# A change to a kernel

A Trainium2 kernel in raw Bass. Each change is traced through the code before it is run; then its result is given, and at the end why.

## The inputs

From the reference program:

~~~python
kernel_name = 'mk_xattn_ffn_d1_seqx_r8_17efa5'
~~~

The reference program's inputs, by name, type and shape:

~~~text
x: float32 [32, 64, 512]
ctx_4096: float32 [32, 64, 512]
L0_xattn_Wq: float32 [64, 64]
L0_xattn_bq: float32 [64]
L0_xattn_Wk: float32 [64, 64]
L0_xattn_bk: float32 [64]
L0_xattn_Wv: float32 [64, 64]
L0_xattn_bv: float32 [64]
L0_xattn_Wo: float32 [64, 64]
L0_xattn_bo: float32 [64]
L0_ffn_qweight: int32 [64, 512]
L0_ffn_qzeros: int32 [4, 64]
L0_ffn_scales: float16 [4, 512]
L0_ffn_g_idx: int32 [512]
L0_ffn_bias: float16 [512]
~~~

## The kernel

This version passes the check below. Parts that the changes do not touch are left out, as marked.

~~~python
from contextlib import ExitStack
import concourse.bass as bass
from concourse import mybir
F32 = mybir.dt.float32
BF16 = mybir.dt.bfloat16
F16 = mybir.dt.float16
I32 = mybir.dt.int32
ALU = mybir.AluOpType
ACT = mybir.ActivationFunctionType
AX = mybir.AxisListType
P = 128
B, C, T = 32, 64, 512
H, WIN = 8, 16
HD = C // H
HH = H // 2
PAIRS = 2
NB = 2 * PAIRS
STEPS = B // NB
QB = 16
KB = 32
NU = T // QB
LEFT = WIN // 2
TP = (NU - 1) * QB + KB
OCT = 8
NQ = NU // 4
NO = NU // OCT
CELLS = OCT * NB
SLOTS = 8
GROUPS, IN_F, OUT_F = 4, 512, 512
NIB = 8
KC = IN_F // P
EPS = 1e-5
MASKED = -1e30
SUM_LAG, NORM_LAG = 2, 3
TURN_LAG, REST_LAG, VALUE_LAG, TAKE_LAG = 4, 5, 6, 7
S_BANKS = 2
ENDING = 5
WARM = 2
LAST_ON_BANK = {0: 6, 1: 7}
class Step:
    def __init__(self, i, k):
        self.i, self.k = i, k
        self.par = k % 2
    def after(self, per, event=0):
        return self.i * (2 * per) + (self.k * per + event + 1)
    def before(self, per):
        return self.i * (2 * per) + self.k * per
    def shift(self, d):
        return Step(self.i, self.k + d)
def run_steps(eng, step, ending):
    step(Step(0, 0), False, False, True, True)
    step(Step(0, 1), False, True, True, True)
    for k in range(2, STEPS - 1):
        step(Step(0, k), True, True, True, True)
    step(Step(0, STEPS - 1), True, True, True, False, range(ENDING))
    ending(Step(0, STEPS - 1), Step(0, STEPS - 2))
def lagged(s, lag, cur, done, at):
    if s >= lag:
        return [(at, s - lag)] if cur else []
    return [(at.shift(-1), s - lag + SLOTS)] if done else []
def lagged_octet(s, lag, cur, done, at):
    return [(st, k // 2) for st, k in lagged(s, lag, cur, done, at) if k % 2 == 0]
def build(nc, x, ctx_in, wq, bq, wk, bk, wv, bv, wo, bo, qweight, qzeros, scales, g_idx, bias, out):
# ... lines 64 to 66 left out
    with ExitStack() as es:
        def sb(name, shape, dt=F32):
            return es.enter_context(nc.sbuf_tensor(name, shape, dt))
        def ps(name):
            return es.enter_context(nc.psum_tensor(name, [P, 512], F32))
        def sem(name):
            return es.enter_context(nc.semaphore(name))
# ... lines 74 to 77 left out
        rstd, shift, rstd2, shift2 = (sb(name, [P, PAIRS]) for name in ("rstd", "shift", "rstd2", "shift2"))
# ... lines 79 to 86 left out
        v_parts = [sb(f"v_parts{i}", [P, 2, 2 * NU * KB], F16) for i in range(2)]
        v_diag = sb("v_diag", [P, 2, NU, H, NB, HD], F16)
        row_max = sb("row_max", [P, S_BANKS, 16], BF16)
        probs = sb("probs", [P, NU // OCT, OCT, NB, KB])
        row_sum = sb("row_sum", [P, 2, CELLS])
        half_sum = sb("half_sum", [P, CELLS, KB // 2])
        inv_sum = sb("inv_sum", [P, 2, CELLS])
        pt = sb("pt", [P, 2, 2, 4, P], F16)
        att = [sb(f"att{i}", [P, NQ, 2, 64]) for i in range(2)]
        xr_sb = sb("xr_sb", [P, PAIRS, T])
        x1s = [sb(f"x1{i}", [P, PAIRS, T]) for i in range(2)]
        stats2 = sb("stats2", [P, PAIRS, 6])
        mean_var2 = sb("mean_var2", [P, PAIRS, 2])
        minus_half = sb("minus_half", [P, PAIRS])
        gate = sb("gate", [P, 1])
        shift_i = sb("shift_i", [P, 1], I32)
        x2 = sb("x2", [P, PAIRS, T])
        x2t = sb("x2t", [P, PAIRS, 2 * KC * P], F16)
        ff16 = sb("ff16", [P, PAIRS, T], F16)
        wq_t = sb("wq_t", [P, P])
        wk_t = sb("wk_t", [P, P])
        wv_t = sb("wv_t", [P, P])
        wo_t = sb("wo_t", [P, 4, P])
        biases = sb("biases", [P, 5])
        bq_sb, bk_sb, bo_sb, bv_sb = biases[:, 0:1], biases[:, 1:2], biases[:, 2:3], biases[:, 3:5]
# ... lines 112 to 123 left out
        def carve(n, dt):
            taken[0] += 2 * n
            return scratch[:, taken[0] - 2 * n:taken[0]].bitcast(dt)
        part_i, part_f = carve(4, I32), carve(4, F32)
        col_i, col_f = carve(P, I32), carve(P, F32)
        ahead, before, beyond = carve(KB, F32), carve(KB, F32), carve(KB, F32)
# ... lines 130 to 133 left out
        s_pair = es.enter_context(nc.psum_tensor("ps_s", [P, 2, 512], F32))
        t_pair = es.enter_context(nc.psum_tensor("ps_t", [P, 2, 512], F32))
        ps_s = [s_pair[:, i, :] for i in range(S_BANKS)]
        ps_t = [t_pair[:, i, :] for i in range(2)]
        ps_o = es.enter_context(nc.psum_tensor("ps_o", [P, 2, 512], F32))
# ... lines 139 to 160 left out
        xr_in = sem("xr_in")
# ... lines 162 to 166 left out
        x1_stats = sem("x1_stats")
# ... lines 168 to 197 left out
        valued = sem("valued")
        att_ready = sem("att_ready")
        wo_done = sem("wo_done")
        x1_ready = sem("x1_ready")
        x2_ready = sem("x2_ready")
        ft_main = sem("ft_main")
        ft_done = sem("ft_done")
        ft_out = sem("ft_out")
        ff_done = sem("ff_done")
        ff_out = sem("ff_out")
        ff_biased = sem("ff_biased")
        out_ready = sem("out_ready")
        last_var = sem("last_var")
        last_rstd = sem("last_rstd")
        N_FFN_LOADS = 3
        N_BIAS_LOADS = 4
        N_LATE_LOADS = 2
        SPREAD = 16 * H
        K_SPREAD = 16 * 2 * PAIRS
        def x_row(at, view):
            if isinstance(at.i, int):
                return view[2 * at.i + at.k]
            return view[bass.ds(at.i * 2 + at.k, 1), :, :, :].rearrange("n p q t -> (n p) q t")
        def bank_of_probs(k):
            return probs[:, k // 2, 4 * (k % 2):4 * (k % 2) + 4, :, :].rearrange("p u b w -> p (u b w)")
        def q_bank(at, pr):
            return ps_o[:, 0, :] if at.k == 0 and pr == 1 else ps_m[0][:, :]
        def k_bank(at, pr):
            return ps_o[:, 1, :] if at.k == 0 and pr == 1 else ps_m[1][:, :]
        def bias_halves(eng, tile, vector):
            for b in range(2):
                eng.dma_start(tile[b * C:(b + 1) * C, :], vector.rearrange("(h c) -> c h", c=HD).unsqueeze(2),
                              allow_slow_non_contiguous=True).then_inc(biases_in, 16)
        def spread_k(eng, at, pr):
            eng.wait_ge(k_rest, at.after(2, pr))
            if at.k < 2:
                eng.wait_ge(k_zeroed, at.k + 1)
            else:
                eng.wait_ge(scored, at.shift(-1).before(8))
            for b in range(2):
                rows = slice(b * C, (b + 1) * C)
                eng.dma_start(k_diag[at.par][rows, pr, b, :, LEFT:LEFT + T], k_parts[rows, :, pr, :]
                              ).then_inc(k_spread, 16)
        def zeros_of_q(half):
            return q_diag[:, half, :, :, :].rearrange("p u h t -> p (u h t)").bitcast(F32)
        def zeros_of_k(par):
            return k_diag[par][:, :, :, :, :].rearrange("p q b a t -> p (q b a t)").bitcast(F32)
        def is_last(at):
            return at.k == STEPS - 1
        def turn_bank(at, q):
            return (ps_s if is_last(at) and q >= 6 else ps_t)[q % 2]
        def value_banks(at, o):
            return t_pair if is_last(at) and o == NO - 1 else ps_o
        def pt_of(at, q):
            if is_last(at) and q >= 6:
                return xn[:, q % 2, :].bitcast(F16).rearrange("p (a u c) -> p a u c", a=2, c=P)
            return pt[:, q % 2, :, :, :]
        def out_bank(at, pr):
            return (ps_s if is_last(at) else ps_m)[pr]
        def x1_of(at, pr):
            return (x_sb if is_last(at) else x1s[at.par])[:, pr, :]
        def x2_of(at, pr):
            return v_parts[1 - at.par][:, pr, 0:2 * T].bitcast(F32) if is_last(at) else x2[:, pr, :]
        def x2t_of(at, pr):
            return c_sb[:, pr, :].bitcast(F16) if is_last(at) else x2t[:, pr, :]
        def ff_of(at, pr):
            return k32[:, pr * T // 2:(pr + 1) * T // 2].bitcast(F16) if is_last(at) else ff16[:, pr, :]
        def of_head(at, o, h):
            rows = slice(h * NB * HD, (h + 1) * NB * HD)
            return (att[at.par][rows, 2 * o:2 * o + 2, :, :].rearrange("p q f (u t) -> p (q f u) t", t=QB),
                    value_banks(at, o)[rows, :, :].rearrange("p q (a h t) -> p (q a) h t", h=HH, t=QB)[:, :, h, :])
        block = es.enter_context(nc.Block())
        @block.sync
        def _(sp):
            def load_x(at):
                if at.k > 0:
                    sp.wait_ge(xn_ready, at.before(2))
                sp.dma_start(x_sb[:, :, :], x_row(at, x_v)).then_inc(x_in, 16)
            def load_c(at):
                if at.k > 0:
                    sp.wait_ge(k_done, at.before(2))
                    sp.wait_ge(v_done, at.before(2))
                sp.dma_start(c_sb[:, :, :], x_row(at, ctx_v)).then_inc(c_in, 16)
            def load_residual(at):
                if at.k > 0:
                    sp.wait_ge(x1_ready, at.before(2))
                sp.dma_start(xr_sb[:, :, :], x_row(at, x_v)).then_inc(xr_in, 16)
            def store(at, pr):
                sp.wait_ge(out_ready, at.after(2, pr))
                sp.dma_start(x_row(at, out_v)[:, pr, :], x1_of(at, pr)).then_inc(stored[pr], 16)
            def spread_q(at, half):
                sp.wait_ge(q_rest, at.after(2, 1))
                if at.k == 0:
                    sp.wait_ge(q_zeroed[half], 1)
                else:
                    sp.wait_ge(scored, at.shift(-1).after(8, 4 * half + 3))
                for h in range(H):
                    sp.dma_start(q_diag[h:P:H, half, :, h, :],
                                 q_parts[h:P:H, half, :, :, :].rearrange("p q a (u t) -> p (q a u) t", t=QB)
                                 ).then_inc(q_spread[half], 16)
            def step(at, done2, done, cur, nxt):
                more = at.k + 2 < STEPS
                for s in range(SLOTS):
# ... lines 301 to 315 left out
            def twice(w):
                return w.unsqueeze(0).broadcast_to([2, C, w.shape[1]])
# ... lines 318 to 337 left out
            load_c(Step(0, 1))
            sp.dma_start(bo_sb, twice(bo.unsqueeze(1))).then_inc(late_in, 16)
            sp.dma_start(bias_sb[:, :], bias.unsqueeze(0).broadcast_to([P, OUT_F])).then_inc(late_in, 16)
            for k in range(STEPS):
# ... lines 342 to 345 left out
            for pr in range(PAIRS):
                sp.wait_ge(stored[pr], 16 * STEPS)
        @block.gpsimd
        def _(pool):
# ... lines 350 to 356 left out
            def root(at, mv, var_done, rs, sh, rs_done):
                pool.wait_ge(var_done, at.after(4, 3))
                pool.tensor_tensor(rs[:, :], mv[:, :, 1], minus_half[:, :], ALU.pow).then_inc(rs_done, 1)
                pool.wait_ge(rs_done, at.after(2, 0))
                pool.tensor_tensor(sh[:, :], mv[:, :, 0], rs[:, :], ALU.mult).then_inc(rs_done, 1)
            def rest_of_q(at, pr):
                pool.wait_ge(q_out, at.after(2, pr))
                pool.tensor_tensor(q_parts[:, :, pr, 1, :], q32[:, :].rearrange("p (f t) -> p f t", f=2),
                                   q_parts[:, :, pr, 0, :], ALU.subtract).then_inc(q_rest, 1)
            def rest_of_k(at, pr):
                pool.wait_ge(k_out, at.after(2, pr))
                pool.tensor_tensor(k_parts[:, 1, pr, :], k32[:, :], k_parts[:, 0, pr, :],
                                   ALU.subtract).then_inc(k_rest, 1)
            def outputs(at, pr):
                if at.k == 0 and pr == 0:
                    pool.wait_ge(late_in, 16 * N_LATE_LOADS)
                pool.wait_ge(ff_out, at.after(2, pr))
                pool.tensor_tensor(ff_of(at, pr), ff_of(at, pr), bias_sb[:, :], ALU.add).then_inc(ff_biased, 1)
                pool.wait_ge(ff_biased, at.after(2, pr))
                pool.tensor_tensor(x1_of(at, pr), x1_of(at, pr), ff_of(at, pr), ALU.add).then_inc(out_ready, 1)
            def half_sums(at, o):
                pool.wait_ge(exped, at.after(8, 2 * o + 1))
                if at.k > 0 or o > 0:
                    pool.wait_ge(summed, at.before(NO) + o)
                src = probs[:, o, :, :, :].rearrange("p u b w -> p (u b) w")
                pool.tensor_tensor(half_sum[:, :, :], src[:, :, 0:KB // 2], src[:, :, KB // 2:KB],
                                   ALU.add).then_inc(halved, 1)
            def normalise(at, o):
                pool.wait_ge(inverted, at.after(NO, o))
                src = probs[:, o, :, :, :].rearrange("p u b w -> p (u b) w")
                pool.tensor_tensor(src, src, inv_sum[:, o % 2, :].unsqueeze(2).broadcast_to([P, CELLS, KB]),
                                   ALU.mult).then_inc(normed, 1)
            def step(at, done2, done, cur, nxt, slots=range(SLOTS)):
                for s in slots:
                    if cur and not done and s == 2:
                        root(at.shift(1), mean_var, x_var, rstd, shift, x_rstd)
                    if cur and s == 6 and at.k + 2 < STEPS:
                        root(at.shift(2), mean_var, x_var, rstd, shift, x_rstd)
                    for st, o in lagged_octet(s, SUM_LAG, cur, done, at):
                        half_sums(st, o)
                    for st, o in lagged_octet(s, NORM_LAG, cur, done, at):
                        normalise(st, o)
                    if done2 and s == (6 if nxt else 4):
                        outputs(at.shift(-2), 0)
                        outputs(at.shift(-2), 1)
                    if done and s == 7:
                        root(at.shift(-1), mean_var2, x1_var, rstd2, shift2, x1_rstd)
                    if nxt and s in (3, 4):
                        rest_of_q(at.shift(1), s - 3)
                    if nxt and s in (4, 5):
                        rest_of_k(at.shift(1), s - 4)
            def root_of_last(pr):
                pool.wait_ge(last_var, 3 * (pr + 1))
                one = slice(pr, pr + 1)
                pool.tensor_tensor(rstd2[:, one], mean_var2[:, pr, 1:2], minus_half[:, one], ALU.pow).then_inc(last_rstd, 1)
                pool.wait_ge(last_rstd, 2 * pr + 1)
                pool.tensor_tensor(shift2[:, one], mean_var2[:, pr, 0:1], rstd2[:, one], ALU.mult).then_inc(last_rstd, 1)
            def ending(last, prev):
                normalise(last, 1)
                half_sums(last, 2)
                normalise(last, 2)
                half_sums(last, 3)
                normalise(last, 3)
                root(prev, mean_var2, x1_var, rstd2, shift2, x1_rstd)
                pool.wait_ge(x2_ready, prev.after(2, 1))
                root_of_last(0)
                root_of_last(1)
# ... lines 424 to 429 left out
        def _(act):
            def normed_rows(pr, src, dst, rs, sh, ready):
                act.activation(dst, src, ACT.Identity, scale=rs[:, pr:pr + 1],
                               bias=sh[:, pr:pr + 1]).then_inc(ready, 1)
            def norm_x(at):
                act.wait_ge(x_rstd, at.after(2, 1))
                act.wait_ge(q_done, at.before(2))
                for pr in range(PAIRS):
                    normed_rows(pr, x_sb[:, pr, :], xn[:, pr, :], rstd, shift, xn_ready)
            def norm_x1(at, pr):
                if is_last(at):
                    act.wait_ge(last_rstd, 2 * (pr + 1))
                    act.wait_ge(v_diag_ready, at.shift(-1).after(2, 1))
                else:
                    act.wait_ge(x1_rstd, at.after(2, 1))
                    if at.k > 0:
                        act.wait_ge(ft_done, at.shift(-1).after(2, pr))
                normed_rows(pr, x1_of(at, pr), x2_of(at, pr), rstd2, shift2, x2_ready)
            def lay_out(tile, n, rows, b):
                return act.activation(tile[rows, b * C:(b + 1) * C], w_rows[rows, n, :], ACT.Copy)
# ... lines 450 to 459 left out
            def weight_turned(n, tile):
                act.wait_ge(w_turned, n + 1)
                src, dst = (ps_s + ps_t)[n][:, 0:P], tile[:, :]
                if n < 2:
                    src = src.rearrange("p (b h c) -> p b h c", b=2, c=HD)
                    dst = dst.rearrange("p (b c h) -> p b h c", b=2, c=HD)
                act.activation(dst, src, ACT.Copy).then_inc(wt_copied, 1)
# ... lines 467 to 474 left out
            def q_taken_out(at, pr):
                act.wait_ge(q_done, at.after(2, pr))
                if at.k == 0:
                    act.activation(q_parts[:, :, pr, 0, :], q_bank(at, pr).rearrange("p (f t) -> p f t", f=2),
                                   ACT.Identity, bias=bq_sb[:, 0:1]).then_inc(q_out, 1)
                    return
                act.wait_ge(q_rest, at.before(2) + pr)
                if at.k > 0 and pr == 0:
                    for half in range(2):
                        act.wait_ge(q_spread[half], at.before(SPREAD))
                act.activation(q32[:, :], ps_m[0][:, :], ACT.Identity, bias=bq_sb[:, 0:1])
                act.activation(q_parts[:, :, pr, 0, :], ps_m[0][:, :].rearrange("p (f t) -> p f t", f=2), ACT.Identity,
                               bias=bq_sb[:, 0:1]).then_inc(q_out, 1)
            def k_taken_out(at, pr):
                act.wait_ge(k_done, at.after(2, pr))
                if at.k == 0:
                    act.activation(k_parts[:, 0, pr, :], k_bank(at, pr), ACT.Identity,
                                   bias=bk_sb[:, 0:1]).then_inc(k_out, 1)
                    return
                act.wait_ge(k_rest, at.before(2) + pr)
                act.activation(k32[:, :], ps_m[1][:, :], ACT.Identity, bias=bk_sb[:, 0:1])
                if at.k > 0 and pr == 0:
                    act.wait_ge(k_spread, at.before(K_SPREAD))
                act.activation(k_parts[:, 0, pr, :], ps_m[1][:, :], ACT.Identity,
                               bias=bk_sb[:, 0:1]).then_inc(k_out, 1)
            def v_half_out(at, half):
                act.wait_ge(v_done, at.after(2, half))
                act.wait_ge(vt_ready, at.before(2))
                act.activation(v_pairs[:, 0, LEFT:LEFT + T, half], ps_m[half][:, :], ACT.Identity,
                               bias=bv_sb[:, half:half + 1]).then_inc(v_out, 1)
            def exp_bank(at, k):
                act.wait_ge(shifted, at.after(8, k))
                if at.k > 0:
                    act.wait_ge(turned, at.shift(-1).after(8, 2 * (k // 2) + 1))
                act.activation(bank_of_probs(k),
                               ps_s[k % S_BANKS][:, :], ACT.Exp, scale=float(HD) ** -0.5).then_inc(exped, 1)
            def window_bank(at, k):
                act.wait_ge(exped, at.after(8, k))
                act.activation(ps_s[k % S_BANKS][:, :].rearrange("p (c w) -> p c w", w=KB),
                               window[:, :].unsqueeze(1).broadcast_to([P, 16, KB]),
                               ACT.Copy).then_inc(windowed, 1)
            def main_of_probs(at, q):
                act.wait_ge(turned, at.after(8, q))
                if (at.k > 0 or q >= 2) and not (is_last(at) and q >= 6):
                    act.wait_ge(valued, at.before(8) + q - 1)
                act.activation(pt_of(at, q)[:, 0, :, :],
                               turn_bank(at, q)[:, :].rearrange("p (u c) -> p u c", c=P), ACT.Copy).then_inc(p_main, 1)
            def take_out(at, o):
                act.wait_ge(valued, at.after(8, 2 * o + 1))
                if o == 0 and at.k > 1:
                    act.wait_ge(wo_done, at.shift(-1).before(2))
                for h in range(HH):
                    op = act.activation(*of_head(at, o, h), ACT.Copy)
                op.then_inc(att_ready, 1)
            def main_of_x2t(at, pr):
                act.wait_ge(ft_done, at.after(2, pr))
                if at.k > 0 and not is_last(at):
                    act.wait_ge(ff_done, at.shift(-1).after(2, pr))
                act.activation(x2t_of(at, pr)[:, 0:T], out_bank(at, pr)[:, :], ACT.Copy).then_inc(ft_main, 1)
            def ffn_out(at, pr):
                act.wait_ge(ff_done, at.after(2, pr))
                if is_last(at):
                    act.wait_ge(k_rest, at.after(2, 1))
                elif at.k > 0:
                    act.wait_ge(out_ready, at.shift(-1).after(2, pr))
                act.activation(ff_of(at, pr), out_bank(at, pr)[:, :], ACT.Copy).then_inc(ff_out, 1)
            def step(at, done2, done, cur, nxt, slots=range(SLOTS)):
                for s in slots:
                    if done2 and s == 1:
# ... lines 544 to 556 left out
                        exp_bank(at, s)
                    for st, o in lagged_octet(s, TAKE_LAG, cur, done, at):
                        take_out(st, o)
                    for st, q in lagged(s, TURN_LAG, cur, done, at):
                        main_of_probs(st, q)
                    if cur:
                        window_bank(at, s)
                    if done and s == 7:
                        norm_x1(at.shift(-1), 0)
                        norm_x1(at.shift(-1), 1)
            def ending(last, prev):
                exp_bank(last, 5)
                take_out(prev, 3)
                main_of_probs(last, 1)
                window_bank(last, 5)
                exp_bank(last, 6)
                main_of_probs(last, 2)
                exp_bank(last, 7)
                main_of_probs(last, 3)
                take_out(last, 0)
                main_of_probs(last, 4)
                take_out(last, 1)
                main_of_probs(last, 5)
                main_of_probs(last, 6)
                main_of_probs(last, 7)
                norm_x1(prev, 0)
                norm_x1(prev, 1)
                take_out(last, 2)
                main_of_x2t(prev, 0)
                main_of_x2t(prev, 1)
                take_out(last, 3)
                norm_x1(last, 0)
                ffn_out(prev, 0)
                main_of_x2t(last, 0)
                norm_x1(last, 1)
                ffn_out(prev, 1)
                main_of_x2t(last, 1)
                ffn_out(last, 0)
                ffn_out(last, 1)
            act.wait_ge(biases_in, 16 * N_BIAS_LOADS)
            for pr in range(PAIRS):
                q_taken_out(Step(0, 0), pr)
            weight_turned(2, wv_t)
# ... lines 600 to 620 left out
        def _(dve):
            counts = {}
            def in_order(signal, *instructions):
                for instruction in instructions:
                    counts[signal.name] = counts.get(signal.name, 0) + 1
                    instruction.then_inc(signal, 1)
                dve.wait_ge(signal, counts[signal.name])
            def statistics(pr, src, st, stats_done):
                dve.bn_stats(st[:, pr, :], src[:, pr, :]).then_inc(stats_done, 1)
            def aggregate(at, st, stats_done, mv, var_done):
                dve.wait_ge(stats_done, at.after(2, 1))
                if at.k == 0:
                    dve.wait_ge(warmed, 1)
                dve.memset(gate[:, :], 0.0)
                for pr in range(PAIRS):
                    dve.bn_aggr(mv[:, pr, :], st[:, pr, :]).then_inc(var_done, 1)
                dve.wait_ge(var_done, at.after(4, 1))
                dve.tensor_scalar(mv[:, :, 0], mv[:, :, 0], -1.0, None, ALU.mult).then_inc(var_done, 1)
                dve.tensor_scalar(mv[:, :, 1], mv[:, :, 1], EPS, None, ALU.add).then_inc(var_done, 1)
            def moments_x(at):
                dve.wait_ge(x_in, at.before(16) + 16)
                for pr in range(PAIRS):
                    statistics(pr, x_sb, stats, x_stats)
                aggregate(at, stats, x_stats, mean_var, x_var)
            def rest_of_first_q(pr):
                dve.wait_ge(q_out, pr + 1)
                dve.scalar_tensor_tensor(q_parts[:, :, pr, 1, :],
                                         q_bank(Step(0, 0), pr).rearrange("p (f t) -> p f t", f=2), bq_sb[:, 0:1],
                                         q_parts[:, :, pr, 0, :], ALU.add, ALU.subtract).then_inc(q_rest, 1)
            def rest_of_first_k(pr):
                dve.wait_ge(k_out, pr + 1)
                dve.scalar_tensor_tensor(k_parts[:, 1, pr, :], k_bank(Step(0, 0), pr), bk_sb[:, 0:1],
                                         k_parts[:, 0, pr, :], ALU.add, ALU.subtract).then_inc(k_rest, 1)
            def rest_of_v(at, half):
                dve.wait_ge(v_out, at.after(2, half))
                dve.scalar_tensor_tensor(v_pairs[:, 1, LEFT:LEFT + T, half], ps_m[half][:, :],
                                         bv_sb[:, half:half + 1], v_pairs[:, 0, LEFT:LEFT + T, half],
                                         ALU.add, ALU.subtract).then_inc(v_rest, 1)
            def turn_v(at, part):
                dve.wait_ge(v_rest if part else v_out, at.after(2, 1))
                keys = v_pairs[:, part, :, :].rearrange("p t e -> p (t e)").bitcast(I32)
                src = bass.AP(keys.tensor, keys.offset, [keys.ap[0], [QB, NU], [1, KB]])
                dst = v_parts[at.par][:, part, :].bitcast(I32).rearrange("p (u c) -> p u c", c=KB)
                dve.transpose(dst, src).then_inc(vt_ready, 1)
            def v_diagonals(at, part, batches):
                if batches[0] == 0:
                    dve.wait_ge(vt_ready, at.after(2, 1))
                    dve.wait_ge(valued, at.before(8) - (4 if part == 0 and at.k else 0))
                blocks = slice(part * NU // 2, (part + 1) * NU // 2)
                src = v_parts[at.par][:, :, :].rearrange("p a (u h c) -> p a u h c", h=H, c=HD)[:, :, blocks]
                for b in batches:
                    op = dve.tensor_scalar(v_diag[:, :, blocks, :, b, :], src, batch_of_row[:, b:b + 1], None, ALU.mult)
                if batches[-1] == NB - 1:
                    op.then_inc(v_diag_ready, 1)
            def maxima(at, k):
                dve.wait_ge(scored, at.after(8, k))
                dve.tensor_reduce(row_max[:, k % S_BANKS, :],
                                  ps_s[k % S_BANKS][:, :].rearrange("p (c w) -> p c w", w=KB),
                                  AX.X, ALU.max).then_inc(maxed, 1)
            def invert(at, o):
                dve.wait_ge(halved, at.after(NO, o))
                dve.tensor_reduce(row_sum[:, o % 2, :], half_sum[:, :, :], AX.X, ALU.add).then_inc(summed, 1)
                dve.wait_ge(summed, at.after(NO, o))
                if at.k > 0 or o >= 2:
                    dve.wait_ge(normed, at.before(NO) + o - 1)
                dve.reciprocal(inv_sum[:, o % 2, :], row_sum[:, o % 2, :]).then_inc(inverted, 1)
            def rest_of_probs(at, q):
                dve.wait_ge(p_main, at.after(8, q))
                dve.tensor_tensor(pt_of(at, q)[:, 1, :, :], turn_bank(at, q)[:, :].rearrange("p (u c) -> p u c", c=P),
                                  pt_of(at, q)[:, 0, :, :], ALU.subtract).then_inc(p_rest, 1)
            def residual(at, pr):
                if at.k == 0 and pr == 0:
                    dve.wait_ge(late_in, 16 * N_LATE_LOADS)
                if pr == 0:
                    dve.wait_ge(xr_in, at.before(16) + 16)
                dve.wait_ge(wo_done, at.after(2, pr))
                if not is_last(at):
                    if at.k > 1:
                        dve.wait_ge(stored[pr], at.shift(-1).before(16))
                dve.scalar_tensor_tensor(x1_of(at, pr), out_bank(at, pr)[:, :], bo_sb[:, 0:1], xr_sb[:, pr, :],
                                         ALU.add, ALU.add).then_inc(x1_ready, 1)
            def moments_x1(at, pr):
                dve.wait_ge(x1_ready, at.after(2, pr))
                statistics(pr, x1s[at.par], stats2, x1_stats)
                if pr == PAIRS - 1:
                    aggregate(at, stats2, x1_stats, mean_var2, x1_var)
            def rest_of_x2t(at, pr):
                dve.wait_ge(ft_main, at.after(2, pr))
                dve.tensor_tensor(x2t_of(at, pr)[:, T:2 * T], out_bank(at, pr)[:, :], x2t_of(at, pr)[:, 0:T],
                                  ALU.subtract).then_inc(ft_out, 1)
            def outputs(at, pr):
                if at.k == STEPS - 2 and pr == 0:
                    dve.wait_ge(out_ready, at.before(2))
                dve.wait_ge(ff_out, at.after(2, pr))
                dve.tensor_tensor(ff_of(at, pr), ff_of(at, pr), bias_sb[:, :], ALU.add).then_inc(ff_biased, 1)
                dve.wait_ge(ff_biased, at.after(2, pr))
                dve.tensor_tensor(x1_of(at, pr), x1_of(at, pr), ff_of(at, pr), ALU.add).then_inc(out_ready, 1)
            def group_tables():
                dve.wait_ge(ffn_in, 16 * N_FFN_LOADS)
                zi = z_i[0:GROUPS, :].rearrange("g (w j) -> g w j", j=NIB)
                g, neg = g_f[0:GROUPS, :], gneg_f[0:GROUPS, :]
                in_order(tables, *(dve.tensor_scalar(zi[:, :, j], z_in[0:GROUPS, :], 4 * j, 15,
                                                     ALU.logical_shift_right, ALU.bitwise_and)
                                   for j in range(NIB)),
# ... lines 725 to 731 left out
            def dequantise(c):
                if c == 0:
                    dve.wait_ge(words_in, 16 * KC)
                in_order(dequant, dve.tensor_tensor(words[c], words[c],
                                                    shift_i[:, 0:1].broadcast_to([P, OUT_F]),
                                                    ALU.logical_shift_right))
                in_order(dequant, dve.tensor_scalar(words[c], words[c], 15, None, ALU.bitwise_and))
                dve.wait_ge(spread, 2 * c + 1)
                in_order(dequant, dve.tensor_tensor(lev_h, words[c], ps_t[c % 2][:, :], ALU.subtract))
                dve.wait_ge(spread, 2 * c + 2)
                in_order(dequant, dve.tensor_tensor(w_ffn[:, c, :], lev_h, ps_o[:, c % 2, :], ALU.mult))
            def step(at, done2, done, cur, nxt, slots=range(SLOTS)):
                for s in slots:
                    if cur:
# ... lines 746 to 762 left out
                        turn_v(at, 1)
                    if cur and s in (2, 4):
                        v_diagonals(at, 0, range(s - 2, s))
                    if done and s in (6, 7):
                        residual(at.shift(-1), s - 6)
                        moments_x1(at.shift(-1), s - 6)
                    if nxt and s == 7:
                        turn_v(at.shift(1), 0)
                    for st, o in lagged_octet(s, SUM_LAG, cur, done, at):
                        invert(st, o)
                    for st, q in lagged(s, REST_LAG, cur, done, at):
                        rest_of_probs(st, q)
            def moments_of_last(last, prev, pr):
                dve.wait_ge(x1_ready, last.after(2, pr))
                dve.bn_stats(stats2[:, pr, :], x1_of(last, pr)).then_inc(x1_stats, 1)
                dve.wait_ge(x1_stats, last.after(2, pr))
                dve.wait_ge(x1_rstd, prev.after(2, 1))
                dve.memset(gate[:, :], 0.0)
                dve.bn_aggr(mean_var2[:, pr, :], stats2[:, pr, :]).then_inc(last_var, 1)
                dve.wait_ge(last_var, 3 * pr + 1)
                dve.tensor_scalar(mean_var2[:, pr, 0:1], mean_var2[:, pr, 0:1], -1.0, None, ALU.mult).then_inc(last_var, 1)
                dve.tensor_scalar(mean_var2[:, pr, 1:2], mean_var2[:, pr, 1:2], EPS, None, ALU.add).then_inc(last_var, 1)
            def ending(last, prev):
                maxima(last, 5)
                rest_of_probs(last, 0)
                v_diagonals(last, 1, range(0, 2))
                maxima(last, 6)
                rest_of_probs(last, 1)
                invert(last, 2)
                residual(prev, 0)
                v_diagonals(last, 1, range(2, 3))
                maxima(last, 7)
                rest_of_probs(last, 2)
                moments_x1(prev, 0)
                invert(last, 3)
                rest_of_probs(last, 3)
                residual(prev, 1)
                moments_x1(prev, 1)
                rest_of_probs(last, 4)
                v_diagonals(last, 1, range(3, 4))
                rest_of_probs(last, 5)
                rest_of_probs(last, 6)
                rest_of_probs(last, 7)
                rest_of_x2t(prev, 0)
                rest_of_x2t(prev, 1)
                for pr in range(PAIRS):
                    residual(last, pr)
                    moments_of_last(last, prev, pr)
                rest_of_x2t(last, 0)
                outputs(prev, 0)
                rest_of_x2t(last, 1)
                outputs(prev, 1)
                outputs(last, 0)
                outputs(last, 1)
            first = Step(0, 0)
            dve.wait_ge(iotas, 2)
            in_order(consts, dve.tensor_scalar(part_i[:, 1:2], part_i[:, 0:1], QB - 1, None, ALU.bitwise_and),
                     dve.tensor_scalar(part_i[:, 2:3], part_i[:, 0:1], 3, H - 1, ALU.logical_shift_right,
                                       ALU.bitwise_and),
                     dve.tensor_scalar(part_i[:, 3:4], part_i[:, 0:1], 5, None, ALU.logical_shift_right),
# ... lines 823 to 851 left out
        def _(pe):
            def turn_weight(bank, n, tile):
                return pe.transpose(bank[:, n * P:(n + 1) * P], tile, ident[:, :])
            def idle_products():
                pe.matmul(ps_o[:, 0, :].rearrange("p (n c) -> p n c", c=P), ident[:, :],
                          ident[:, :].unsqueeze(1).broadcast_to([P, 4, P]), start=True, stop=True)
            def turn_first(n, tile):
                pe.wait_ge(laid, n + 1)
                turn_weight((ps_s + ps_t)[n], 0, tile).then_inc(w_turned, 1)
            pe.wait_ge(ident_ready, 1)
            for _ in range(WARM):
# ... lines 863 to 866 left out
            def spread_groups(c):
# ... lines 868 to 878 left out
                if c > 1:
                    pe.wait_ge(dequant, 4 * c - 4)
                pe.matmul(ps_o[:, c % 2, :], hot, s_h[0:GROUPS, :], start=True, stop=True).then_inc(spread, 1)
            def bank_free(at, pr):
                if at.k > 0:
                    pe.wait_ge(v_rest, at.shift(-1).after(2, pr))
                if at.k > 2:
                    pe.wait_ge(ff_out, at.shift(-3).after(2, pr))
            def project_q(at, pr):
                pe.wait_ge(xn_ready, at.after(2, pr))
                if pr == 0:
                    bank_free(at, 0)
                elif at.k > 0:
                    pe.wait_ge(q_out, at.after(2, 0))
                pe.matmul(q_bank(at, pr), wq_t[:, :], xn[:, pr, :], start=True, stop=True).then_inc(q_done, 1)
            def project_k(at, pr):
                if pr == 0:
                    pe.wait_ge(c_in, at.before(16) + 16)
                    bank_free(at, 1)
                elif at.k > 0:
                    pe.wait_ge(k_out, at.after(2, 0))
                pe.matmul(k_bank(at, pr), wk_t[:, :], c_sb[:, pr, :], start=True, stop=True).then_inc(k_done, 1)
            def project_v(at, half):
                if at.k > 0:
                    pe.wait_ge(k_out if half else q_out, at.after(2, 1))
                else:
                    pe.wait_ge(k_rest if half else q_rest, 1)
                for pr in range(PAIRS):
                    last = pe.matmul(ps_m[half][pr * 64:pr * 64 + 64, :], wv_t[:, half * 64:half * 64 + 64],
                                     c_sb[:, pr, :], start=True, stop=True)
                last.then_inc(v_done, 1)
            def scores(at, k):
                bank = ps_s[k % S_BANKS]
                if k == 0:
                    pe.wait_ge(k_spread, at.before(K_SPREAD) + K_SPREAD)
                if k in (0, 4):
                    pe.wait_ge(q_spread[k // 4], at.before(SPREAD) + SPREAD)
                if k >= S_BANKS:
                    pe.wait_ge(windowed, at.after(8, k - S_BANKS))
                elif at.k > 0:
                    pe.wait_ge(windowed, at.shift(-1).after(8, LAST_ON_BANK[k]))
                for u in range(4):
                    blk = 4 * k + u
                    for pr in range(PAIRS):
                        cell = (u * PAIRS + pr) * 2 * KB
                        for qp, kp in ((0, 0), (0, 1), (1, 0)):
                            last = pe.matmul(bank[:, cell:cell + 2 * KB].rearrange("p (b w) -> p b w", b=2),
                                             q_diag[:, k // 4, (pr * 2 + qp) * NU // 2 + blk % (NU // 2), :, :]
                                             .rearrange("p h t -> p (h t)"),
                                             k_diag[at.par][:, pr, :, kp, blk * QB:blk * QB + KB],
                                             start=False, stop=False, skip_group_check=True)
                last.then_inc(scored, 1)
            def shift_scores(at, k):
                pe.wait_ge(maxed, at.after(8, k))
                pe.matmul(ps_s[k % S_BANKS][:, :].rearrange("p (c w) -> p c w", w=KB), minus_ident[:, :],
                          row_max[:, k % S_BANKS, :].unsqueeze(2).broadcast_to([P, 16, KB]),
                          start=False, stop=True, skip_group_check=True).then_inc(shifted, 1)
            def turn_probs(at, q):
                pe.wait_ge(normed, at.after(NO, q // 2))
                if is_last(at) and q >= 6:
                    pe.wait_ge(exped, at.after(8, q))
                elif at.k > 0 or q >= 2:
                    pe.wait_ge(p_rest, at.before(8) + q - 1)
                else:
                    pe.wait_ge(dequant, 4 * KC - 1 - 4 * (1 - q))
                for j in range(4):
                    last = pe.transpose(turn_bank(at, q)[:, j * P:(j + 1) * P],
                                        probs[:, q // 2, 4 * (q % 2) + j, :, :].rearrange("p b w -> p (b w)"),
                                        ident[:, :])
                last.then_inc(turned, 1)
            def values(at, q):
                if q in (0, NQ // 2):
                    pe.wait_ge(v_diag_ready, at.after(2, q // (NQ // 2)))
                pe.wait_ge(p_rest, at.after(8, q))
                if (at.k > 0 or q >= 2) and not (is_last(at) and q >= 6):
                    pe.wait_ge(att_ready, at.before(NO) + q // 2)
                elif q == 0:
                    pe.wait_ge(dequant, 4 * KC)
                for half in range(2):
                    for j in range(4):
                        cell = (half * 4 + j) * 64
                        terms = ((0, 0), (0, 1), (1, 0))
                        for n, (vp, pp) in enumerate(terms):
                            last = pe.matmul(value_banks(at, q // 2)[:, q % 2, cell:cell + 64],
                                             v_diag[:, vp, 4 * q + j, half * HH:(half + 1) * HH, :, :]
                                             .rearrange("p h b c -> p (h b c)"),
                                             pt_of(at, q)[:, pp, j, half * 64:half * 64 + 64],
                                             start=n == 0, stop=n == len(terms) - 1)
                last.then_inc(valued, 1)
            def project_out(at, pr, nxt, quads=range(NQ)):
                pe.wait_ge(att_ready, at.after(NO, quads[-1] // 2))
                if is_last(at):
                    pe.wait_ge(p_rest, at.after(8, 6 + pr))
                elif nxt:
                    pe.wait_ge(v_rest, at.shift(2).after(2, pr))
                else:
                    pe.wait_ge(ff_out, at.shift(-1).after(2, pr))
                some = slice(quads[0], quads[-1] + 1)
                for half in range(2):
                    last = pe.matmul(out_bank(at, pr)[:, quads[0] * 64:(quads[-1] + 1) * 64], wo_t[:, 2 * pr + half, :],
                                     att[at.par][:, some, half, :], start=half == 0, stop=half == 1)
                if quads[-1] == NQ - 1:
                    last.then_inc(wo_done, 1)
            def turn_x2(at, pr):
                pe.wait_ge(x2_ready, at.after(2, pr))
                for c in range(KC):
                    last = pe.transpose(out_bank(at, pr)[:, c * P:(c + 1) * P], x2_of(at, pr)[:, c * P:(c + 1) * P], ident[:, :])
                last.then_inc(ft_done, 1)
            def feed_forward(at, pr):
                pe.wait_ge(ft_out, at.after(2, pr))
                for n in range(2 * KC):
                    last = pe.matmul(out_bank(at, pr)[:, :], x2t_of(at, pr)[:, n * P:(n + 1) * P], w_ffn[:, n % KC, :],
                                     start=n == 0, stop=n == 2 * KC - 1)
                last.then_inc(ff_done, 1)
            def step(at, done2, done, cur, nxt, slots=range(SLOTS)):
                for s in slots:
                    if cur and not done and s in (1, 2):
# ... lines 996 to 1011 left out
                    if nxt and s in (2, 3):
                        project_q(at.shift(1), s - 2)
                    if nxt and s in (3, 4):
                        project_k(at.shift(1), s - 3)
                    if nxt and s in (4, 5):
                        project_v(at.shift(1), s - 4)
                    if done and s in (5, 6):
                        project_out(at.shift(-1), s - 5, nxt)
            def ending(last, prev):
                values(prev, 7)
                shift_scores(last, 5)
                turn_probs(last, 1)
                scores(last, 6)
                project_out(prev, 0, False)
                project_out(prev, 1, False)
                values(last, 0)
                shift_scores(last, 6)
                turn_probs(last, 2)
                scores(last, 7)
                values(last, 1)
                shift_scores(last, 7)
                turn_probs(last, 3)
                values(last, 2)
                turn_probs(last, 4)
                values(last, 3)
                turn_probs(last, 5)
                turn_probs(last, 6)
                turn_probs(last, 7)
                values(last, 4)
                values(last, 5)
                turn_x2(prev, 0)
                turn_x2(prev, 1)
                values(last, 6)
                values(last, 7)
                for pr in range(PAIRS):
                    project_out(last, pr, False, range(0, 6))
                    project_out(last, pr, False, range(6, NQ))
                feed_forward(prev, 0)
                turn_x2(last, 0)
                feed_forward(prev, 1)
                turn_x2(last, 1)
                feed_forward(last, 0)
                feed_forward(last, 1)
            first = Step(0, 0)
            pe.wait_ge(wt_copied, 2)
            for pr in range(PAIRS):
                project_q(first, pr)
            turn_first(2, wv_in)
            for pr in range(PAIRS):
# ... lines 1061 to 1077 left out
_INS = ['x', 'ctx_4096', 'L0_xattn_Wq', 'L0_xattn_bq', 'L0_xattn_Wk', 'L0_xattn_bk', 'L0_xattn_Wv', 'L0_xattn_bv',
        'L0_xattn_Wo', 'L0_xattn_bo', 'L0_ffn_qweight', 'L0_ffn_qzeros', 'L0_ffn_scales', 'L0_ffn_g_idx',
        'L0_ffn_bias']
def kernel(**inputs):
# ... lines 1082 to 1087 left out
    for name in _INS:
        a = _np.ascontiguousarray(inputs[name])
        arrays[f"in_{name}"] = a
        args.append(nc.dram_tensor(f"in_{name}", a.shape, _mybir.dt.from_np(a.dtype), kind="ExternalInput").ap())
    result = nc.dram_tensor("result", (B, C, T), F32, kind="ExternalOutput").ap()
# ... lines 1093 to 1096 left out
~~~

## The check

Each version is built for the chip and then run in the instruction-level simulator with its race detector on. The run must end, and the outputs must be finite and agree with the reference within bounds. A version can fail by a data race, a semaphore race, a deadlock, NaN or inf, wrong values, a read of memory that it has not written, or a refusal by the build. The simulator fills memory that was never written with NaN and refuses most reads of bytes that still belong to an earlier tile.

## Change 1, to the kernel above

~~~diff
--- before.py
+++ after.py
@@ -37,6 +37,7 @@
 ENDING = 5
 WARM = 2
 LAST_ON_BANK = {0: 6, 1: 7}
+LAST_PARTS = (slice(0, 6 * 64), slice(6 * 64, T))
 class Step:
     def __init__(self, i, k):
         self.i, self.k = i, k
@@ -96,6 +97,7 @@
         xr_sb = sb("xr_sb", [P, PAIRS, T])
         x1s = [sb(f"x1{i}", [P, PAIRS, T]) for i in range(2)]
         stats2 = sb("stats2", [P, PAIRS, 6])
+        last_stats = sb("last_stats", [P, PAIRS, 2, 6])
         mean_var2 = sb("mean_var2", [P, PAIRS, 2])
         minus_half = sb("minus_half", [P, PAIRS])
         gate = sb("gate", [P, 1])
@@ -207,6 +209,9 @@
         ff_out = sem("ff_out")
         ff_biased = sem("ff_biased")
         out_ready = sem("out_ready")
+        last_out = sem("last_out")
+        last_x1 = sem("last_x1")
+        last_moments = sem("last_moments")
         last_var = sem("last_var")
         last_rstd = sem("last_rstd")
         N_FFN_LOADS = 3
@@ -396,7 +401,7 @@
                         half_sums(st, o)
                     for st, o in lagged_octet(s, NORM_LAG, cur, done, at):
                         normalise(st, o)
-                    if done2 and s == (6 if nxt else 4):
+                    if done2 and nxt and s == 6:
                         outputs(at.shift(-2), 0)
                         outputs(at.shift(-2), 1)
                     if done and s == 7:
@@ -566,25 +571,25 @@
                         norm_x1(at.shift(-1), 1)
             def ending(last, prev):
                 exp_bank(last, 5)
+                window_bank(last, 5)
                 take_out(prev, 3)
                 main_of_probs(last, 1)
-                window_bank(last, 5)
                 exp_bank(last, 6)
                 main_of_probs(last, 2)
                 exp_bank(last, 7)
+                take_out(last, 0)
                 main_of_probs(last, 3)
-                take_out(last, 0)
                 main_of_probs(last, 4)
                 take_out(last, 1)
                 main_of_probs(last, 5)
                 main_of_probs(last, 6)
                 main_of_probs(last, 7)
                 norm_x1(prev, 0)
+                take_out(last, 2)
                 norm_x1(prev, 1)
-                take_out(last, 2)
                 main_of_x2t(prev, 0)
+                take_out(last, 3)
                 main_of_x2t(prev, 1)
-                take_out(last, 3)
                 norm_x1(last, 0)
                 ffn_out(prev, 0)
                 main_of_x2t(last, 0)
@@ -709,7 +714,7 @@
                 dve.tensor_tensor(x2t_of(at, pr)[:, T:2 * T], out_bank(at, pr)[:, :], x2t_of(at, pr)[:, 0:T],
                                   ALU.subtract).then_inc(ft_out, 1)
             def outputs(at, pr):
-                if at.k == STEPS - 2 and pr == 0:
+                if at.k == STEPS - 3 and pr == 0:
                     dve.wait_ge(out_ready, at.before(2))
                 dve.wait_ge(ff_out, at.after(2, pr))
                 dve.tensor_tensor(ff_of(at, pr), ff_of(at, pr), bias_sb[:, :], ALU.add).then_inc(ff_biased, 1)
@@ -772,13 +777,20 @@
                         invert(st, o)
                     for st, q in lagged(s, REST_LAG, cur, done, at):
                         rest_of_probs(st, q)
-            def moments_of_last(last, prev, pr):
-                dve.wait_ge(x1_ready, last.after(2, pr))
-                dve.bn_stats(stats2[:, pr, :], x1_of(last, pr)).then_inc(x1_stats, 1)
-                dve.wait_ge(x1_stats, last.after(2, pr))
+            def residual_of_last(last, pr, part):
+                cols = LAST_PARTS[part]
+                if pr == 0 and part == 0:
+                    dve.wait_ge(xr_in, last.before(16) + 16)
+                dve.wait_ge(last_out, 2 * part + pr + 1)
+                dve.scalar_tensor_tensor(x1_of(last, pr)[:, cols], out_bank(last, pr)[:, cols], bo_sb[:, 0:1],
+                                         xr_sb[:, pr, cols], ALU.add, ALU.add).then_inc(last_x1, 1)
+                dve.wait_ge(last_x1, 2 * part + pr + 1)
+                dve.bn_stats(last_stats[:, pr, part, :], x1_of(last, pr)[:, cols]).then_inc(last_moments, 1)
+            def moments_of_last(prev, pr):
+                dve.wait_ge(last_moments, 3 + pr)
                 dve.wait_ge(x1_rstd, prev.after(2, 1))
                 dve.memset(gate[:, :], 0.0)
-                dve.bn_aggr(mean_var2[:, pr, :], stats2[:, pr, :]).then_inc(last_var, 1)
+                dve.bn_aggr(mean_var2[:, pr, :], last_stats[:, pr, :, :].rearrange("p a s -> p (a s)")).then_inc(last_var, 1)
                 dve.wait_ge(last_var, 3 * pr + 1)
                 dve.tensor_scalar(mean_var2[:, pr, 0:1], mean_var2[:, pr, 0:1], -1.0, None, ALU.mult).then_inc(last_var, 1)
                 dve.tensor_scalar(mean_var2[:, pr, 1:2], mean_var2[:, pr, 1:2], EPS, None, ALU.add).then_inc(last_var, 1)
@@ -789,25 +801,28 @@
                 maxima(last, 6)
                 rest_of_probs(last, 1)
                 invert(last, 2)
-                residual(prev, 0)
-                v_diagonals(last, 1, range(2, 3))
                 maxima(last, 7)
                 rest_of_probs(last, 2)
-                moments_x1(prev, 0)
+                v_diagonals(last, 1, range(2, NB))
                 invert(last, 3)
                 rest_of_probs(last, 3)
+                residual(prev, 0)
+                moments_x1(prev, 0)
+                rest_of_probs(last, 4)
                 residual(prev, 1)
                 moments_x1(prev, 1)
-                rest_of_probs(last, 4)
-                v_diagonals(last, 1, range(3, 4))
                 rest_of_probs(last, 5)
                 rest_of_probs(last, 6)
                 rest_of_probs(last, 7)
+                outputs(prev.shift(-1), 0)
                 rest_of_x2t(prev, 0)
+                outputs(prev.shift(-1), 1)
+                for part in range(2):
+                    for pr in range(PAIRS):
+                        residual_of_last(last, pr, part)
+                        if part == 1:
+                            moments_of_last(prev, pr)
                 rest_of_x2t(prev, 1)
-                for pr in range(PAIRS):
-                    residual(last, pr)
-                    moments_of_last(last, prev, pr)
                 rest_of_x2t(last, 0)
                 outputs(prev, 0)
                 rest_of_x2t(last, 1)
@@ -977,8 +992,7 @@
                 for half in range(2):
                     last = pe.matmul(out_bank(at, pr)[:, quads[0] * 64:(quads[-1] + 1) * 64], wo_t[:, 2 * pr + half, :],
                                      att[at.par][:, some, half, :], start=half == 0, stop=half == 1)
-                if quads[-1] == NQ - 1:
-                    last.then_inc(wo_done, 1)
+                last.then_inc(last_out if is_last(at) else wo_done, 1)
             def turn_x2(at, pr):
                 pe.wait_ge(x2_ready, at.after(2, pr))
                 for c in range(KC):
@@ -1022,17 +1036,17 @@
                 shift_scores(last, 5)
                 turn_probs(last, 1)
                 scores(last, 6)
-                project_out(prev, 0, False)
-                project_out(prev, 1, False)
                 values(last, 0)
                 shift_scores(last, 6)
                 turn_probs(last, 2)
                 scores(last, 7)
                 values(last, 1)
                 shift_scores(last, 7)
+                project_out(prev, 0, False)
                 turn_probs(last, 3)
                 values(last, 2)
                 turn_probs(last, 4)
+                project_out(prev, 1, False)
                 values(last, 3)
                 turn_probs(last, 5)
                 turn_probs(last, 6)
@@ -1040,12 +1054,12 @@
                 values(last, 4)
                 values(last, 5)
                 turn_x2(prev, 0)
-                turn_x2(prev, 1)
                 values(last, 6)
                 values(last, 7)
-                for pr in range(PAIRS):
-                    project_out(last, pr, False, range(0, 6))
-                    project_out(last, pr, False, range(6, NQ))
+                for quads in (range(0, 6), range(6, NQ)):
+                    for pr in range(PAIRS):
+                        project_out(last, pr, False, quads)
+                turn_x2(prev, 1)
                 feed_forward(prev, 0)
                 turn_x2(last, 0)
                 feed_forward(prev, 1)
~~~

### Trace

1. Hunks in order.
 - `LAST_PARTS`: column slices 0:384 and 384:512.
 - `last_stats` [P, 2, 2, 6]: 96 bytes per partition.
 - Semaphores `last_out`, `last_x1`, `last_moments`.
 - Pool `step`: `outputs` runs only under `nxt`, so the step 5 outputs leave Pool.
 - ACT `ending`: `window_bank(last, 5)`, several `take_out` calls and `norm_x1(prev, 1)` move.
 - DVE `outputs`: the gate becomes `STEPS - 3`.
 - DVE: `residual_of_last` works on (pr, part) and `moments_of_last` on pr, touching `ps_s[pr]`, `x_sb`, `xr_sb` and `last_stats`.
 - DVE `ending`: reordered, gains `outputs(prev.shift(-1), ·)`.
 - PE `project_out`: increments `last_out` on every call for the last step, and `wo_done` otherwise.
 - PE `ending`: `project_out(prev)` moves later, the last projection goes part by part, and `turn_x2(prev, 1)` comes after it.

2. Constants: STEPS = 8, so last is step 7 and prev is step 6. NU = 32, NQ = 8, NO = 4. `is_last` gives `out_bank(last, pr)` = `ps_s[pr]`, a single 2 KiB bank of 512 fp32, and `x1_of(last, pr)` = `x_sb[:, pr, :]`.

3. Do the step 5 outputs mix semaphore owners? Pool runs `outputs(at.shift(-2))` for k = 2..6, that is steps 0..4, giving `out_ready` 10 and `ff_biased` 10. DVE reaches `outputs(Step 5, 0)` and waits `out_ready` ≥ `at.before(2)` = 10 before its first increment. The following wait, `ff_biased` ≥ 11, can then be met only by DVE's own increment. `bias_sb` was covered for DVE by the `late_in` wait in `residual` at k = 0. Counts agree.

4. Do readers of step 5's output still get it? `ffn_out(prev, pr)` waits `out_ready` ≥ 11 + pr before overwriting `ff16`. DVE issues both outputs before anything that needs `ffn_out(prev)`. `x1s[1]` belongs to step 5, step 6 writes `x1s[0]`, and step 7 uses `x_sb`. SP's placement of `store` and `load_residual` is in left-out lines of `step`. The printed `load_residual(7)` needs `x1_ready` 14, which DVE produces before `outputs(5)`, so either order of store 5 and that load can proceed. The relative place of `load_residual(6)` cannot be seen and is not judged.

5. Do the removed increments starve a waiter? `wo_done` now ends at 14. Its printed waits are `take_out` at step 7, needing `Step 6.before(2)` = 12, and `residual` up to step 6, needing 14. `x1_ready` also ends at 14, and `load_residual(7)` needs exactly 14. `x1_stats` ends at 14, which `aggregate` for step 6 asks for. None is short.

6. Do the new counts match? PE order is (part 0, pr 0), (0, 1), (1, 0), (1, 1), so `last_out` is 1, 2, 3, 4. DVE waits `2 * part + pr + 1`, the same sequence. `last_x1` and `last_moments` follow the same loop on DVE. `moments_of_last(prev, 0)` waits `last_moments` 3 and pr 1 waits 4, by when both parts of that pr are finished. `last_var` runs 1..3 then 4..6, matching `root_of_last`, which waits 3 and 6.

7. Are the statistics legal and initialised? `bn_stats` writes six values into `last_stats[:, pr, part, :]`, and `bn_aggr` reads the contiguous twelve after both were signalled. Parts have 384 and 128 elements, so aggregation must weigh by count. The Trainium skill does not say how `bn_aggr` weighs unequal parts, so this point stays a modest uncertainty for the values.

8. Is there a cycle in the endings?
 - ACT `take_out(last, 0)` waits `values(last, 1)`, which PE issues before `project_out(prev, 0)` and `turn_probs(3)`. `values(last, 1)` needs `rest_of_probs(1)`, which follows `main_of_probs(1)`, already issued by ACT.
 - `project_out(prev, 0)` needs `att_ready` 28 from `take_out(prev, 3)` and step 5's `ff_out` 11; neither depends on later DVE work in the ending.
 - `values(2)` needs `att_ready` 29, from `take_out(last, 0)`.
 - `residual(prev, 1)` needs `wo_done` 14, which follows `turn_probs(4)`; that needs `normed` from `invert(2)`, issued earlier on DVE.
 - `values(4)` needs `att_ready` 30, from `take_out(last, 1)`, before `main_of_probs(5)`.
 - `take_out(last, 3)` needs `values(7)`, which follows `turn_x2(prev, 0)`; that needs `norm_x1(prev, 0)`, already passed on ACT.
 - `norm_x1(last, 0)` needs `last_var` 3, hence `last_out` 3, issued before any PE wait on it.
 The printed order drains.

9. Is `ps_s[pr]` free at the first projection? `project_out(last, pr, ..., range(0, 6))` waits `p_rest` ≥ 56 + 6 + pr + 1, so DVE's read of the turned probabilities in `ps_s[pr]` is finished, and ACT's `p_main` read precedes that. Start is safe.

10. Is the second projection ordered after DVE's read of the first part? Sequence on bank `ps_s[0]`:
 - PE part 0 writes columns 0:384 and raises `last_out` to 1.
 - DVE `residual_of_last(last, 0, 0)` waits `last_out` ≥ 1 and reads `out_bank(last, pr)[:, cols]`, columns 0:384.
 - PE goes to pr 1 part 0, then `project_out(last, 0, False, range(6, NQ))` writes columns 384:512 of `ps_s[0]`.
 The waits of that last call are `att_ready` ≥ 28 + 4 = 32 and `p_rest` ≥ 63. Neither is raised by the residual. In the version before, the increment came only `if quads[-1] == NQ - 1`, so DVE started after both parts.

11. Could `att_ready` 32 carry the order indirectly? It comes from `take_out(last, 3)`, which waits `valued` 64. On ACT before it stand `norm_x1(prev, 1)` and `main_of_x2t(prev, 0)`. The latter waits `ft_done` and step 5's `ff_done`, not `ft_out` or any later DVE result. The latest DVE events on the path are `rest_of_probs(7)`, awaited by `values(7)`, and `moments_x1(prev, 1)` through Pool's root. All precede `residual_of_last`. `last_x1` is awaited by DVE alone. Nothing makes the PE write wait for the DVE read, nor the read for the later write.

12. Does the disjointness of columns excuse it? The Trainium skill's PSUM page says that TensorE writing and VectorE reading one bank and 32-partition quadrant at once is a `PSUM_COLLISION`, disjoint columns included, and that ordering must be by bank × quadrant. Both accesses here cover all 128 partitions of one bank, so all four quadrants coincide. The same holds for `ps_s[1]`: DVE's part 0 read after `last_out` 2 against PE's part 1 write.

13. Does the `start=half == 0` of part 1 damage part 0? It clears the written bits of the bank, not its data, and part 0's group is already closed. Values in columns 0:384 survive, so the defect is one of concurrency and not of accumulation.

14. Do the later users of these banks behave? `turn_x2(last, pr)` waits `x2_ready`, which passes through `last_rstd` and `last_var` from DVE after both parts were read. `turn_x2(prev, 1)` and `feed_forward(prev, ·)` use `ps_m` and wait on `x2_ready` and `ft_out`. These are ordered by bank.

15. Weighing: the counts, buffers and endings hold on the printed lines, with unequal `bn_aggr` parts and SP's left-out order as smaller doubts. The fault ranked first is the unordered DVE read of `ps_s[pr][:, 0:384]` against the PE write of `ps_s[pr][:, 384:512]`. A detector that goes by bank is expected to report it; one that goes by bytes alone would let it through. The forecast is a data race of the PSUM bank kind.

Verdict before the run: it fails with a data race (chance of passing: 30 in 100).

### Result

The version failed with a data race.

~~~text
PsumBankConflict: PSUM bank conflict (core 0): DVE READ(ps_s) and the earlier PE WRITE(ps_s) both use PSUM bank 0, partitions 0-31, and nothing orders them: the earlier instruction is PE instruction #3658 and engine DVE is only synchronized with PE instructions through #3654.
Prior Instruction I-6964 :  PE Matmult out=[dt.float32@ps_s_set+384:[[1024, 128], [1, 128]]] in=[dt.float32@att1_set+832:[[1024, 128], [128, 2], [1, 64]], dt.float32@wo_t_set+128:[[512, 128], [1, 128]]] start_tensor_calc=False stop_tensor_calc=True tile_size=(128, 128) tile_position=(0, 0)  update:S[last_out]++1
Current Instruction I-2681 : DVE TensorScalarPtr wait:S[last_out]>=1 out=[dt.float32@x_sb_set:[[1024, 128], [1, 384]]] in=[dt.float32@ps_s_set:[[1024, 128], [1, 384]], dt.float32@biases_set+2:[[5, 128], [1, 1]], dt.float32@xr_sb_set:[[1024, 128], [1, 384]]] op0=AluOpType.add reverse0=False op1=AluOpType.add reverse1=False apply_transpose=False is_tensor_scalar_addr=False is_scalar_tensor_tensor=True is_tensor_tensor_scan=False negate_second_output=False  update:S[last_x1]++1
~~~

## Trying a fix

Steps 10 to 12 found it. The message pairs the earlier write at `ps_s_set+384` with DVE's `ps_s_set` read, released by `last_out` 1. PE must await that bank's first `last_x1` before its second part, which keeps the split; `ps_s[1]` needs the same.

~~~diff
--- before.py
+++ after.py
@@ -985,4 +985,6 @@
                 if is_last(at):
                     pe.wait_ge(p_rest, at.after(8, 6 + pr))
+                    if quads[0] > 0:
+                        pe.wait_ge(last_x1, pr + 1)
                 elif nxt:
                     pe.wait_ge(v_rest, at.shift(2).after(2, pr))
~~~

`last_x1` reaches 1 and 2 when the two part 0 reads complete, so each later write follows its bank's read. DVE reaches those reads after `rest_of_x2t(prev, 0)`, whose PE input is issued before the projections, so no cycle appears. Counts 3 and 4 come from work that follows the waits. Left are SP's left-out order and the twelve-value `bn_aggr`, which the first fault may have hidden; a pass is likelier than not. Chance of passing: 82 in 100.

The patched version passed the check.

The run confirms the added wait as a cure; the patched version was not run on a chip. It gives up the overlap of each second projection with the first read of its bank. A later DVE wait would also do, losing the early read. The forecast's "Counts 3 and 4 come from work that follows the waits" is false for count 3 and PE's second wait: it is safe because DVE first waits `last_x1` ≥ 2.

## Why change 1 failed

The deciding rule is in the message and on the Trainium skill's PSUM page: accesses by two engines must be ordered by bank and quadrant. In the passing kernel `if quads[-1] == NQ - 1` withheld the signal until both parts were written. By that page overlap on a chip raises `PSUM_COLLISION`, disjoint columns included, and colliding reads mostly return wrong data; the chip case is not run.

The trace in hindsight. The forecast was right. Steps 10 to 12 decided it, and they hold. The message names pair 0; the same exposure of `ps_s[1]` in step 12 follows from the code, and the patched version makes that pair's second part wait too. The pass settles, for the simulator, the unequal `bn_aggr` parts of step 7 and the SP order left open in step 4, since neither is altered by the repair. Step 4 marked its reliance on left-out lines.

To carry over. When a change signals a consumer after each part of a PSUM bank instead of after the whole, check whether the producer's next write to that bank and quadrant waits for the read by a consumer on another engine, or that read for the write; disjoint columns do not separate them.
